# A change to a kernel

A Trainium2 kernel in raw Bass. Each change is traced through the code before it is run; then its result is given, and at the end why.

## The inputs

From the reference program:

~~~python
kernel_name = 'mk_vit_tower_d1_tok_img1024_r4_26cbeb'
~~~

The reference program's inputs, by name, type and shape:

~~~text
x: float32 [32, 3, 112, 112]
L0_tok_W: float32 [256, 768]
L0_tok_b: float32 [256]
L0_attn_w_attn: float32 [256, 768]
L0_attn_w_proj: float32 [256, 256]
L0_attn_lambda_q1: float32 [8]
L0_attn_lambda_q2: float32 [8]
L0_attn_lambda_k1: float32 [8]
L0_attn_lambda_k2: float32 [8]
L0_attn_gamma: float32 [16]
L0_ffn_Wg: float32 [16, 256]
L0_ffn_We_gate: float32 [16, 128, 256]
L0_ffn_We_up: float32 [16, 128, 256]
L0_ffn_We_down: float32 [16, 256, 128]
L0_ffn_Ws_gate: float32 [512, 256]
L0_ffn_Ws_up: float32 [512, 256]
L0_ffn_Ws_down: float32 [256, 512]
L0_ffn_Wsg: float32 [1, 256]
~~~

## The kernel

This version passes the check below. Parts that the changes do not touch are left out, as marked.

~~~python
from contextlib import ExitStack
import concourse.bass as bass
from concourse import mybir
F32 = mybir.dt.float32
F32R = mybir.dt.float32r
BF16 = mybir.dt.bfloat16
I32 = mybir.dt.int32
U32 = mybir.dt.uint32
ALU = mybir.AluOpType
ACT = mybir.ActivationFunctionType
AX = mybir.AxisListType
IMAGES, S, D, PIX = 32, 49, 256, 768
TOK = IMAGES * S
TT = 2 * S
NT = TOK // TT
# ... lines 16 to 24 left out
CHUNK = 4 * S
NCHUNK = TOK // CHUNK
E, TOPK, HID, SH_HID = 16, 2, 128, 512
BLK = 128
NBLK = (TOK * TOPK + E * (BLK - 1)) // BLK
YR = 8
SH = 8 * S
NSH = TOK // SH
SH1 = 2
SB = SH_HID // 128
EGU = E * KD * 2 * HID
WE = EGU + E * D
SGU = SB * KD * 2 * HID
WSH = SGU + SB * D
STG = 1024
# ... lines 40 to 64 left out
def build(nc, xt, wt, tb, wa, wp, gam, lam, wg, we, wsh, cst, out):
    ctx = ExitStack()
    with ctx:
        V, A, T, G, SP = nc.vector, nc.scalar, nc.tensor, nc.gpsimd, nc.sync
        def sem(name):
            return ctx.enter_context(nc.semaphore(name))
# ... lines 71 to 87 left out
        sig = keep("sig", [TT, NT])
        woff = keep("woff", [1, NBLK // 4 + 1, 8], I32)
        one_bf = keep("one_bf", [128, 128], BF16)
        up_bf = keep("up_bf", [128, 128], BF16)
# ... lines 92 to 175 left out
        we_h = la("we_h", [128, WE], F32R)
        we_l = la("we_l", [128, WE], F32R)
        wsh_h = la("wsh_h", [128, WSH], F32R)
        wsh_l = la("wsh_l", [128, WSH], F32R)
# ... lines 180 to 183 left out
        h2r = [la(f"h2r{n}", [TT, D]) for n in range(2)]
        acc = [la(f"acc{n}", [TT, D]) for n in range(2)]
# ... lines 186 to 188 left out
        stg = [ma(f"stg{n}", [128, STG]) for n in range(3)]
# ... lines 190 to 195 left out
        excl = ma("excl", [TT, E, NT])
# ... lines 197 to 201 left out
        slotf = ma("slotf", [TT, E, NT])
# ... lines 203 to 224 left out
        bank = [ctx.enter_context(nc.psum_tensor(f"bank{n}", [128, 512], F32)) for n in range(8)]
# ... lines 226 to 243 left out
        qk_made, part0, rest1, part1, part2 = (sem(n) for n in ("qk_made", "part0", "rest1", "part1", "part2"))
# ... lines 245 to 252 left out
        ao_done, ao_turned, aT_hi, aT_lo, projected = (
            sem(n) for n in ("ao_done", "ao_turned", "aT_hi", "aT_lo", "projected"))
        h2_done, st2_done, mv2_done, ve2_done, ln2_done, q0_done = (
            sem(n) for n in ("h2_done", "st2_done", "mv2_done", "ve2_done", "ln2_done", "q0_done"))
        hn2_kept = sem("hn2_kept")
        newton2, hn2_done, hn2_turned, h2T_done, h2T_hi, h2T_lo = (
            sem(n) for n in ("newton2", "hn2_done", "hn2_turned", "h2T_done", "h2T_hi", "h2T_lo"))
        gated, logit_done = sem("gated"), sem("logit_done")
        h2_out = [sem(f"h2_out{n}") for n in range(2)]
        gate_diff, slots_known, eids_known, weights_known, routing = (
            sem(n) for n in ("gate_diff", "slots_known", "eids_known", "weights_known", "routing"))
        chosen = sem("chosen")
# ... lines 265 to 271 stand in the diff
        acc_out = [sem(f"acc_out{n}") for n in range(2)]
        bx_in = [sem(f"bx_in{n}") for n in range(4)]
        b_turned, b_hi, b_lo, b_gu, b_silu, b_h, b_hturned, b_hhi, b_hlo, b_y, b_ykept = (
            sem("b_" + n) for n in ("turned", "hi", "lo", "gu", "silu", "h", "hturned", "hhi", "hlo", "y", "ykept"))
# ... lines 276 to 280 left out
        def need(eng, s, value):
            if isinstance(value, int) and value <= 0:
                return
            eng.wait_ge(s, value)
# ... lines 285 to 291 stand in the diff
                if begin and q == 0:
                    begin(b)
                for ahead, step in steps:
                    if isinstance(b, int) and not 0 <= b + ahead < count:
                        continue
                    step(b + ahead, (q + ahead) % mod)
            for b in range(-lead, 4):
                turn(b, b % mod)
            with eng.Fori(4 // mod, count // mod - 1) as t:
                for q in range(mod):
                    turn(mod * t + q, q)
            for b in range(count - mod, count + lag):
                turn(b, b % mod)
        def embedding(eng, steps):
            pipeline(eng, steps, NT, 2, 1, 3)
        def blocks(eng, steps, begin=None):
# ... lines 308 to 313 stand in the diff
                    if kind == "half":
                        back = k < lag[0]
                        c_, k_, cc_ = (c - 1, k - lag[0] + 8, 1 - cc) if back else (c, k - lag[0], cc)
                        if not isinstance(c_, int) or 0 <= c_ < NCHUNK:
                            step(c_, k_, cc_)
                    elif kind == "qk":
                        m = k - lag[0]
# ... lines 321 to 327 stand in the diff
            def chunk(c, cc):
                for k in range(8):
                    half(c, k, cc, isinstance(c, int) and c >= NCHUNK - 1)
            chunk(0, 0)
            chunk(1, 1)
# ... lines 333 to 339 stand in the diff
        def _(sp):
            def row(value):
                return value if isinstance(value, int) else sp.snap(value)
            def load_x(i, b):
                r = row(i * 128)
                need(sp, x_lo, i - 1)
                need(sp, x_hi, i - 1)
                sp.dma_start(xr[b][:].rearrange("p k t -> p (k t)"), xt[bass.ds(r, 128), :]).then_inc(x_in[b], 16)
            load_x(0, 0)
            for n in range(WTP):
                cols = slice(n * KP * D // WTP, (n + 1) * KP * D // WTP)
# ... lines 351 to 358 left out
            with sp.Fori(1, NT // 2) as t:
# ... lines 360 to 362 left out
            def load_vx(n, c):
                tile = row(2 * c + n // 2)
                free = row(8 * c - 6 + 2 * n)
# ... lines 366 to 368 left out
                for j in range(2):
                    sp.dma_start(vx[n][49 * j:49 * j + 49, j, :],
                                 vst[r:r + 49, bass.ds(tile, 1), :, :].rearrange("p a b c -> p (a b c)")).then_inc(vx_in[n], 16)
            def stack(c, cc):
                free = row(8 * (c - 1))
                for m in range(4):
                    dst = (Qs, Ks)[m // 2][cc]
                    jj = m % 2
                    made = row(4 * c + m + 1)
                    if m == 0:
                        need(sp, scored, free)
                    sp.wait_ge(part2, made)
                    sp.wait_ge(part1, made)
                    for r, part in enumerate((QPART, KPART)[m // 2]):
                        at_row = SLOT * jj + 8 * r
                        sp.dma_start(dst[at_row:at_row + 8, :, :], parts[:, m, part, :]).then_inc(stacked[cc], 16)
# ... lines 385 to 388 left out
            def chunk(c, cc, last=False):
                if not last:
                    stack(c + 1, 1 - cc)
                for p in range(2):
                    if not (isinstance(c, int) and c == 0):
# ... lines 394 to 397 left out
            def store_h2(pair, b):
                r = row(pair * TT)
                sp.wait_ge(h2_done, pair + 1)
                sp.dma_start(h2_dram[bass.ds(r, TT), :], h2[b][:]).then_inc(h2_out[b], 16)
            chunk(0, 0)
            chunk(1, 1)
            with sp.Fori(1, NCHUNK // 2 - 1) as s:
                chunk(2 * s, 0)
                chunk(2 * s + 1, 1)
            chunk(NCHUNK - 2, 0)
            chunk(NCHUNK - 1, 1, last=True)
            store_h2(NT - 2, 0)
            store_h2(NT - 1, 1)
            sp.wait_ge(logit_done, NT)
# ... lines 412 to 421 stand in the diff
                sp.dma_start(h2r[b][:], h2_dram[bass.ds(r, TT), :]).then_inc(h2_in[b], 16)
            def store_acc(t, b):
                r = row(t * TT)
                sp.wait_ge(sh_acc, t + 1)
                sp.dma_start(acc_dram[bass.ds(r, TT), :], acc[b][:]).then_inc(acc_out[b], 16)
            def shared_tiles(c, last):
                for tt in range(4):
                    if not (last and tt >= 2):
# ... lines 430 to 444 stand in the diff
                sp.dma_start(bx[q][:], slots_x[bass.ds(r, BLK), :]).then_inc(bx_in[q], 16)
            def store_block(b, q):
# ... lines 447 to 463 stand in the diff
                sp.wait_ge(acc_out[par], 16 * (t // 2 + 1))
                need(sp, part_sum, t - 1)
                sp.dma_start(accr[par][:], acc_dram[t * TT:(t + 1) * TT, :]).then_inc(acc_in[par], 16)
            def store_out(t, par):
                sp.wait_ge(fin_done, t + 1)
                sp.dma_start(out[t * TT:(t + 1) * TT, :], fin[par][:]).then_inc(fin_out[par], 16)
# ... lines 470 to 479 stand in the diff
                store_out(t, t % 2)
            sp.wait_ge(fin_out[0], 16 * NT // 2)
            sp.wait_ge(fin_out[1], 16 * NT // 2)
        @block.gpsimd
        def _(pool):
            def split_lo(i, b):
                pool.wait_ge(x_hi, i + 1)
                need(pool, embedded, i - 1)
                G.tensor_tensor(x_l[b][:], xr[b][:], x_h[b][:].bitcast(F32), ALU.subtract).then_inc(x_lo, 1)
            split_lo(0, 0)
            split_lo(1, 1)
            with pool.Fori(1, NT // 2) as t:
                split_lo(2 * t, 0)
                split_lo(2 * t + 1, 1)
            G.memset(zero[:], 0.0).then_inc(pool_init, 1)
            G.memset(three[:], 3.0).then_inc(pool_init, 1)
            G.memset(woff[:], 0).then_inc(pool_init, 1)
            G.memset(vst[:, :, :, 32:VW], 1.0).then_inc(pool_init, 1)
            for n in range(4):
                G.memset(vx[n][:], 0.0).then_inc(pool_init, 1)
            zx = slots_x.rearrange("(n p r) d -> n p (r d)", p=128, r=5)
            def norm_tile(tile, b):
# ... lines 502 to 504 left out
                G.tensor_tensor(sq[:], a, a, ALU.mult).then_inc(sq_done, 1)
                pool.wait_ge(r0_done, tile + 1)
                G.tensor_tensor(nt1[:], r0[:], r0[:], ALU.mult).then_inc(newton, 1)
                pool.wait_ge(newton, 4 * tile + 1)
                G.tensor_tensor(nt2[:], nt1[:], ms2[:], ALU.mult).then_inc(newton, 1)
                pool.wait_ge(newton, 4 * tile + 2)
                G.tensor_tensor(nt3[:], three[:], nt2[:], ALU.subtract).then_inc(newton, 1)
                pool.wait_ge(newton, 4 * tile + 3)
                G.tensor_tensor(rr[:], r0[:], nt3[:], ALU.mult).then_inc(newton, 1)
                pool.wait_ge(newton, 4 * tile + 4)
                need(pool, ao_turned, tile)
                G.tensor_tensor(ao[:].rearrange("p i h d -> p (i h) d"), a,
                                bc(rr[:].unsqueeze(2), [128, 2 * HP, 16]), ALU.mult).then_inc(ao_done, 1)
            pool.wait_ge(pool_init, 8)
            with pool.Fori(0, NZ) as t:
# ... lines 520 to 525 stand in the diff
                for i in range(NT):
                    G.indirect_dma_start(out=slots_x, out_offset=bass.IndirectOffsetOnAxis(ap=slot_u[:, k, i:i + 1], axis=0),
                                         in_=hn2[:, i, :], in_offset=None).then_inc(scattered, 16)
            for q in range(4):
                pool.wait_ge(by_out[q], 16 * NBLK // 4)
            for i in range(NT):
                if i >= YR:
                    pool.wait_ge(fin_done, i - YR + 1)
                for k in range(TOPK):
                    G.indirect_dma_start(out=hn2[:, TOPK * (i % YR) + k, :], out_offset=None, in_=slots_y,
                                         in_offset=bass.IndirectOffsetOnAxis(ap=slot_u[:, k, i:i + 1], axis=0)).then_inc(y_in[i % YR], 16)
        @block.scalar
        def _(act):
            A.preload_act_table_set("natural_log_exp_and_others")
            for n in range(WTP):
                k = slice(n * KP // WTP, (n + 1) * KP // WTP)
                if n == 0:
                    act.wait_ge(x_in[0], 16)
                    A.activation(x_h[0][:], xr[0][:], ACT.Copy).then_inc(x_hi, 1)
                act.wait_ge(wt_in[n], 16)
                A.activation(wt_h[:, k], wraw[:].rearrange("p (k n) -> p k n", k=KP)[:, k], ACT.Copy).then_inc(wt_hi, 1)
            def split_x(i, b):
                if isinstance(i, int) and i == 0:
# ... lines 549 to 551 left out
                A.activation(x_h[b][:], xr[b][:], ACT.Copy).then_inc(x_hi, 1)
            def split_wa(i, b):
                if isinstance(i, int) and i == 2:
                    act.wait_ge(wa_in, 16)
                    A.activation(wa_h[:], war[:], ACT.Copy).then_inc(wa_hi, 1)
            def guess(i, b):
                act.wait_ge(h_var, i + 1)
                A.activation(ln1[b][:], ve1[b][:], ACT.Ln).then_inc(h_ln, 1)
                act.wait_ge(h_ln, i + 1)
                need(act, h_newton, 3 * i - 3)
                A.activation(y1[b][:], ln1[b][:], ACT.Exp, scale=-0.5).then_inc(h_guess, 1)
            def keep_hT(i, b):
                act.wait_ge(hn_turned, i + 1)
                A.activation(hT_h[:, :, bass.ds(i * TT, TT)],
                             bank[4 + b][:, 0:KD * TT].rearrange("p (k t) -> p k t", k=KD), ACT.Copy).then_inc(hT_hi, 1)
            embedding(act, [(1, split_x), (-1, guess), (-3, keep_hT), (0, split_wa)])
            act.wait_ge(lam_b, 1)
            A.activation(laml[:], lam2[:], ACT.Exp).then_inc(lam_c, 1)
            act.wait_ge(wp_g, 1)
            A.activation(wp_h[:], wpg[:], ACT.Copy).then_inc(wp_hi, 1)
# ... lines 572 to 576 left out
            def part_1(c, m, cc):
                act.wait_ge(rest1, 4 * c + m + 1)
                A.activation(parts[:, m, 1, :], rest[m % 2][:], ACT.Copy).then_inc(part1, 1)
# ... lines 580 to 583 left out
            for i in range(NT):
                act.wait_ge(v_made, i + 1)
                A.activation(vst[:, i, :, 0:32], bank[4 + i % 2][0:TT, 0:D].rearrange("p (h n) -> p h n", h=HP),
                             ACT.Copy).then_inc(v_kept, 1)
            def exp_half(c, k, cc):
# ... lines 589 to 591 left out
                A.activation(PT[b][:].rearrange("p a t -> p (a t)"), bank[2 + b][0:TT, :], ACT.Exp).then_inc(exped, 1)
            def post(what, tile, b, c, k):
                if what == "R":
                    act.wait_ge(ms2_done, tile + 1)
                    A.activation(lnr[:], ms2[:], ACT.Ln).then_inc(ln_done, 1)
                    act.wait_ge(ln_done, tile + 1)
                    need(act, newton, 4 * tile)
                    A.activation(r0[:], lnr[:], ACT.Exp, scale=-0.5).then_inc(r0_done, 1)
                elif what == "A":
                    act.wait_ge(ao_turned, tile + 1)
                    need(act, projected, tile)
                    A.activation(aT_h[:], bank[6 + b][:, 0:256].rearrange("p (i j t) -> p j i t", i=2, j=2)[:, :, :, 0:S],
                                 ACT.Copy).then_inc(aT_hi, 1)
                elif what == "P":
                    act.wait_ge(ve2_done, tile + 1)
                    A.activation(ln2[:], ve2[:], ACT.Ln).then_inc(ln2_done, 1)
                    act.wait_ge(ln2_done, tile + 1)
                    need(act, newton2, 3 * tile)
                    A.activation(q0[:], ln2[:], ACT.Exp, scale=-0.5).then_inc(q0_done, 1)
                elif what == "N":
# ... lines 612 to 614 left out
                    A.activation(h2T[:].rearrange("p k t -> p (k t)"), bank[6 + b][:, 0:KD * TT], ACT.Copy).then_inc(h2T_done, 1)
                    A.activation(hn2[:, bass.ds(tile, 1), :].rearrange("p a n -> p (a n)"), hn2w[b][:], ACT.Copy).then_inc(hn2_kept, 1)
                    act.wait_ge(h2T_done, tile + 1)
                    A.activation(hn2T_h[:, :, bass.ds(tile * TT, TT)], h2T[:], ACT.Copy).then_inc(h2T_hi, 1)
                elif what == "G":
                    act.wait_ge(gated, tile + 1)
# ... lines 621 to 647 stand in the diff
                act.wait_ge(b_turned, b + 1)
                need(act, b_gu, b - 1)
                A.activation(bxT_h[par][:].rearrange("p k t -> p (k t)"), bank[par][:, 0:D], ACT.Copy).then_inc(b_hi, 1)
            def block_silu(b, q):
# ... lines 652 to 654 left out
                A.activation(bsg[par][:], bank[2 + par][:, 0:HID], ACT.Silu).then_inc(b_silu, 1)
            def block_hhi(b, q):
                par = q % 2
                act.wait_ge(b_hturned, b + 1)
                need(act, b_y, b - 1)
                A.activation(bhT_h[par][:], bank[4 + par][:, 0:BLK], ACT.Copy).then_inc(b_hhi, 1)
            def block_keep(b, q):
                act.wait_ge(b_y, b + 1)
# ... lines 663 to 669 stand in the diff
            for n in range(WTP):
                k = slice(n * KP // WTP, (n + 1) * KP // WTP)
                dve.wait_ge(wt_hi, n + 1)
                V.tensor_tensor(wt_l[:, k], wraw[:].rearrange("p (k n) -> p k n", k=KP)[:, k],
                                wt_h[:, k].bitcast(F32), ALU.subtract).then_inc(wt_lo, 1)
            dve.wait_ge(small_in, 64)
            def h_of(i):
                return h[:, bass.ds(i, 1), :].rearrange("p a n -> p (a n)")
            def embed_out(i, b):
                dve.wait_ge(embedded, i + 1)
                V.tensor_tensor(h_of(i), bank[6 + b][0:TT, 0:D], bias[:], ALU.add).then_inc(h_done, 1)
# ... lines 681 to 688 left out
            def variance(i, b):
                dve.wait_ge(h_aggr, i + 1)
                V.tensor_scalar(ve1[b][:], mv1[b][:, 1:2], EPS, None, ALU.add).then_inc(h_var, 1)
# ... lines 692 to 694 left out
            def newton_b(i, b):
                dve.wait_ge(h_newton, 3 * i + 1)
                V.tensor_scalar(yn1[b][:], yx1[b][:], -0.5, 1.5, ALU.mult, ALU.add).then_inc(h_newton, 1)
# ... lines 698 to 700 left out
            def norm(i, b):
                dve.wait_ge(h_newton, 3 * i + 3)
                need(dve, hn_turned, i - 1)
                V.tensor_scalar(hn[b][:], h_of(i), mv1[b][:, 0:1], rs1[b][:], ALU.subtract, ALU.mult).then_inc(hn_done, 1)
            def keep_lo(i, b):
                dve.wait_ge(hT_hi, i + 1)
                V.tensor_tensor(hT_l[:, :, bass.ds(i * TT, TT)],
                                bank[4 + b][:, 0:KD * TT].rearrange("p (k t) -> p k t", k=KD),
                                hT_h[:, :, bass.ds(i * TT, TT)].bitcast(F32), ALU.subtract).then_inc(hT_lo, 1)
            def split_wa(i, b):
                if isinstance(i, int) and i == 2:
                    dve.wait_ge(wa_hi, 1)
                    V.tensor_tensor(wa_l[:], war[:], wa_h[:].bitcast(F32), ALU.subtract).then_inc(wa_lo, 1)
# ... lines 714 to 717 left out
            V.tensor_reduce(lam2[:], lamt[:], AX.X, ALU.add).then_inc(lam_b, 1)
            dve.wait_ge(lam_c, 1)
            V.tensor_tensor(lamd[:], laml[:, 1:2], laml[:, 0:1], ALU.subtract).then_inc(lam_d, 1)
            dve.wait_ge(lam_d, 1)
            V.tensor_scalar(neglam[:], lamd[:], -LAMBDA_INIT, None, ALU.add).then_inc(lam_e, 1)
# ... lines 723 to 727 left out
            V.tensor_copy(one_bf[:], cs[:, C_ONE:C_ONE + 128]).then_inc(init_done, 1)
            V.tensor_copy(up_bf[:], cs[:, C_UP:C_UP + 128]).then_inc(init_done, 1)
            dve.wait_ge(wp_hi, 1)
            V.tensor_tensor(wp_l[:], wpg[:], wp_h[:].bitcast(F32), ALU.subtract).then_inc(wp_lo, 1)
            def qk_rest(c, m, cc):
                dve.wait_ge(part0, 4 * c + m + 1)
                V.scalar_tensor_tensor(rest[m % 2][:], bank[6 + m % 2][:, 0:CHUNK], 0.125 if m < 2 else 1.0, parts[:, m, 0, :],
                                       ALU.mult, ALU.subtract).then_inc(rest1, 1)
            def part_2(c, m, cc):
                dve.wait_ge(part1, 4 * c + m + 1)
                V.tensor_tensor(parts[:, m, 2, :], rest[m % 2][:], parts[:, m, 1, :], ALU.subtract).then_inc(part2, 1)
# ... lines 739 to 748 left out
            def centre(c, k, cc):
# ... lines 750 to 752 left out
                V.tensor_tensor(Sm[b][:].rearrange("p m (j s) -> p (m j) s", j=2), s3,
                                bc(smax[b][:].unsqueeze(2), [128, 8, S]), ALU.subtract).then_inc(centred, 1)
# ... lines 755 to 767 left out
            def difference(c, k, cc):
# ... lines 769 to 772 left out
                V.scalar_tensor_tensor(att[tb_][:, img, 4 * b:4 * b + 4, :], o4[:, :, 1, :], neglam[:, 0:1], o4[:, :, 0, :],
                                       ALU.mult, ALU.add).then_inc(att_done, 1)
            def post(what, tile, b, c, k):
                if what == "R":
                    dve.wait_ge(sq_done, tile + 1)
                    V.tensor_reduce(ms[:], sq[:], AX.X, ALU.add).then_inc(ms_done, 1)
                    dve.wait_ge(ms_done, tile + 1)
                    V.tensor_scalar(ms2[:], ms[:], 1.0 / 16.0, EPS, ALU.mult, ALU.add).then_inc(ms2_done, 1)
                elif what == "A":
                    dve.wait_ge(aT_hi, tile + 1)
                    V.tensor_tensor(aT_l[:], bank[6 + b][:, 0:256].rearrange("p (i j t) -> p j i t", i=2, j=2)[:, :, :, 0:S],
                                    aT_h[:].bitcast(F32), ALU.subtract).then_inc(aT_lo, 1)
                elif what == "P":
                    dve.wait_ge(projected, tile + 1)
                    need(dve, h2_out[b], 8 * tile - 8 * b)
                    V.tensor_tensor(h2[b][:], bank[7 - b][0:TT, 0:D], h_of(tile), ALU.add).then_inc(h2_done, 1)
                    dve.wait_ge(h2_done, tile + 1)
# ... lines 790 to 794 left out
                    V.tensor_scalar(ve2[:], mv2[:, 1:2], EPS, None, ALU.add).then_inc(ve2_done, 1)
                elif what == "n":
# ... lines 797 to 799 left out
                    V.tensor_scalar(q2[:], q1[:], -0.5, 1.5, ALU.mult, ALU.add).then_inc(newton2, 1)
# ... lines 801 to 805 left out
                    V.tensor_scalar(hn2w[b][:], h2[b][:], mv2[:, 0:1], rs2[:],
                                    ALU.subtract, ALU.mult).then_inc(hn2_done, 1)
                elif what == "N":
                    dve.wait_ge(h2T_hi, tile + 1)
                    tok = bass.ds(tile * TT, TT)
                    V.tensor_tensor(hn2T_l[:, :, tok], h2T[:], hn2T_h[:, :, tok].bitcast(F32), ALU.subtract).then_inc(h2T_lo, 1)
            attention(dve, ("half", 0, row_max), ("half", 3, row_sums), ("half", 0, centre), ("half", 3, normalise),
                      ("qk", 1, part_2), ("qk", 0, qk_rest), ("post", post), ("half", 3, difference))
# ... lines 814 to 818 left out
            def link(ins):
                done[0] += 1
                ins.then_inc(routing, 1)
                dve.wait_ge(routing, done[0])
# ... lines 823 to 828 left out
            V.tensor_tensor(dl[:], mx8[:, :, 1], mx8[:, :, 0], ALU.subtract).then_inc(gate_diff, 1)
            done[0] += NT
            dve.wait_ge(routing, done[0])
            link(V.tensor_copy(ixf[:], ix8[:, :, 0:TOPK].rearrange("p i k -> p k i")))
            iota = cs[0:TT, C_IOTA:C_IOTA + E]
            for k in range(TOPK):
# ... lines 835 to 841 stand in the diff
            link(V.tensor_scalar(cnts[:], cnt[:], 7, None, ALU.logical_shift_right))
# ... lines 843 to 849 stand in the diff
                link(V.tensor_reduce(slotr[:, k], slotf[:].rearrange("p e i -> p i e"), AX.X, ALU.add))
            V.tensor_copy(slot_u[:], slotr[:]).then_inc(slots_known, 1)
            link(V.tensor_tensor(ecmp[:], bc(cumb[0:1, :].unsqueeze(1), [1, NBLK, E]),
                                 bc(cs[0:1, C_BLK:C_BLK + NBLK].unsqueeze(2), [1, NBLK, E]), ALU.is_le))
            link(V.tensor_reduce(esum[:], ecmp[:], AX.X, ALU.add))
            link(V.tensor_scalar(eid[:].rearrange("p a b -> p (a b)"), esum[:], float(E - 1), None, ALU.min))
            nq = NBLK // 4
            V.tensor_scalar(woff[:, 0:nq, 0:4], eid[:], float(KD * 2 * HID), None, ALU.mult).then_inc(eids_known, 1)
            V.tensor_scalar(woff[:, 1:nq + 1, 4:6], eid[:, :, 2:4], float(D), float(EGU), ALU.mult, ALU.add).then_inc(eids_known, 1)
            V.tensor_scalar(woff[:, 0:nq, 6:8], eid[:, :, 0:2], float(D), float(EGU), ALU.mult, ALU.add).then_inc(eids_known, 1)
            dve.wait_ge(e_exp, 2)
            link(V.tensor_scalar(ed1[:], ed[:], 1.0, None, ALU.add))
            link(V.reciprocal(w1[:], ed1[:]))
# ... lines 863 to 897 stand in the diff
                dve.wait_ge(b_hi, b + 1)
                V.tensor_tensor(bxT_l[par][:].rearrange("p k t -> p (k t)"), bank[par][:, 0:D],
                                bxT_h[par][:].rearrange("p k t -> p (k t)").bitcast(F32), ALU.subtract).then_inc(b_lo, 1)
# ... lines 901 to 905 left out
            def block_hlo(b, q):
                par = q % 2
                dve.wait_ge(b_hhi, b + 1)
                V.tensor_tensor(bhT_l[par][:], bank[4 + par][:, 0:BLK], bhT_h[par][:].bitcast(F32), ALU.subtract).then_inc(b_hlo, 1)
            blocks(dve, [(1, block_lo), (0, block_h), (-1, block_hlo)])
            def combine(t):
                par, y = t % 2, TOPK * (t % YR)
                dve.wait_ge(acc_in[par], 16 * (t // 2 + 1))
                dve.wait_ge(y_in[t % YR], 32 * (t // YR + 1))
                need(dve, fin_done, t - 1)
                V.scalar_tensor_tensor(psum1[par][:], hn2[:, y, :], w1[:, t:t + 1], accr[par][:], ALU.mult, ALU.add).then_inc(part_sum, 1)
                dve.wait_ge(part_sum, t + 1)
# ... lines 918 to 926 stand in the diff
        def _(pe):
            def product(out, pairs):
                n = 3 * len(pairs)
                for m, (lh, ll, rh, rl) in enumerate(pairs):
                    for q, (a, b) in enumerate(((lh, rh), (lh, rl), (ll, rh))):
                        last = T.matmul(out, a, b, start=(3 * m + q == 0), stop=(3 * m + q == n - 1))
                return last
            def embed(i, b):
                pe.wait_ge(x_lo, i + 1)
                need(pe, h_done, i - 1)
                for k in range(KP):
                    if isinstance(i, int) and i == 0 and k % (KP // WTP) == 0:
                        pe.wait_ge(wt_lo, k // (KP // WTP) + 1)
                    xh, xl, wh, wl = x_h[b][:, k, :], x_l[b][:, k, :], wt_h[:, k, :], wt_l[:, k, :]
                    for q, (lhs, rhs) in enumerate(((xh, wh), (xh, wl), (xl, wh))):
                        last = T.matmul(bank[6 + b][0:TT, 0:D], lhs, rhs, start=(k == 0 and q == 0), stop=(k == KP - 1 and q == 2))
                last.then_inc(embedded, 1)
            def turn_hn(i, b):
# ... lines 945 to 947 left out
                for k in range(KD):
                    last = T.transpose(bank[4 + b][:, k * TT:(k + 1) * TT], hn[b][:, k * 128:(k + 1) * 128], ident[0:TT, 0:TT])
# ... lines 950 to 953 left out
            def qk(c, m, cc):
                need(pe, rest1, 4 * c + m - 1)
                need(pe, (h2_done, h2T_done, aT_lo, h2_done)[m], 2 * c + (-4, -4, -3, -3)[m])
                tok = bass.ds(c * CHUNK, CHUNK)
# ... lines 958 to 962 left out
            for i in range(NT):
                need(pe, v_kept, i - 1)
                tok = slice(i * TT, (i + 1) * TT)
# ... lines 966 to 971 left out
            def scores(c, k, cc):
# ... lines 973 to 976 left out
                for m in range(8):
                    for jj in range(2):
                        r = slice(SLOT * jj, SLOT * jj + 8 * PARTS)
                        q = 8 * b + m
                        last = T.matmul(bank[b][SLOT * jj:SLOT * jj + S, m * S:(m + 1) * S], Qs[cc][r, q, n * S:(n + 1) * S],
                                        Ks[cc][r, q, n * S:(n + 1) * S], start=False, stop=(m == 7), skip_group_check=True)
                last.then_inc(scored, 1)
            def turn(c, k, cc):
# ... lines 985 to 987 left out
                for m in range(4):
                    last = T.transpose(bank[2 + b][0:TT, m * 128:(m + 1) * 128], Sm[b][:, m, :], ident)
                last.then_inc(turned, 1)
            def weigh(c, k, cc):
# ... lines 992 to 995 left out
                for m in range(4):
                    h0 = (4 * b + m) * VW
                    last = T.matmul(bank[4 + b][:, m * 2 * VW:(m + 1) * 2 * VW].rearrange("p (j n) -> p j n", j=2), PT[b][:, m, :],
                                    vx[n][:, :, h0:h0 + VW], start=True, stop=True)
                last.then_inc(weighed, 1)
            def post(what, tile, b, c, k):
                made = 4 * (c + 1) + min(k, 4) if not isinstance(c, int) else min(4 * (c + 1) + min(k, 4), 4 * NCHUNK)
# ... lines 1003 to 1017 stand in the diff
                    pe.wait_ge(hn2_done, tile + 1)
                    need(pe, logit_done, tile)
                    for k_ in range(KD):
                        end = T.transpose(bank[6 + b][:, k_ * TT:(k_ + 1) * TT], hn2w[b][:, k_ * 128:(k_ + 1) * 128], ident[0:TT, 0:TT])
# ... lines 1022 to 1062 stand in the diff
                par = q % 2
                pe.wait_ge(bx_in[q], 4 * b + 16 - 4 * q)
                need(pe, b_lo, b - 1)
                for k in range(KD):
                    last = T.transpose(bank[par][:, k * BLK:(k + 1) * BLK], bx[q][:, k * 128:(k + 1) * 128], ident)
                last.then_inc(b_turned, 1)
            offsets = [T.alloc_register(f"offset{n}") for n in range(8)]
            at = [None] * 8
            def expert_weights(b):
                T.load(offsets, woff[:].rearrange("p a n -> p (a n)")[0:1, bass.ds(2 * b, 8)])
                for n in range(8):
                    low, high = (0, (E - 1) * KD * 2 * HID) if n < 4 else (0, EGU + (E - 1) * D)
                    at[n] = T.snap(offsets[n], min_val=low, max_val=high)
            def block_gu(b, q):
                par = q % 2
                e = at[q]
                pe.wait_ge(b_lo, b + 1)
                need(pe, b_h, b - 1)
                product(bank[2 + par][:, 0:2 * HID], [(bxT_h[par][:, k, :], bxT_l[par][:, k, :],
                                                       we_h[:, bass.ds(e + k * 2 * HID, 2 * HID)],
                                                       we_l[:, bass.ds(e + k * 2 * HID, 2 * HID)])
                                                      for k in range(KD)]).then_inc(b_gu, 1)
            def block_hturn(b, q):
# ... lines 1086 to 1088 left out
                T.transpose(bank[4 + par][:, 0:BLK], bh[par][:], ident).then_inc(b_hturned, 1)
            def block_down(b, q):
                par = q % 2
                e = at[4 + (q + 2) % 4]
                pe.wait_ge(b_hlo, b + 1)
                need(pe, b_ykept, b - 1)
                product(bank[6 + par][:, 0:D], [(bhT_h[par][:], bhT_l[par][:], we_h[:, bass.ds(e, D)],
# ... lines 1096 to 1102 stand in the diff
    import concourse.bacc as bacc
    from concourse import mybir as mb
    from concourse.bass_utils import run_bass_kernel_spmd
    a = {k: np.asarray(v) for k, v in inputs.items()}
# ... lines 1107 to 1112 left out
    sgu = np.concatenate([a["L0_ffn_Ws_gate"].reshape(SB, HID, D), a["L0_ffn_Ws_up"].reshape(SB, HID, D)], axis=1)
    def gate_up(w):
        return w.reshape(w.shape[0], 2 * HID, KD, 128).transpose(3, 0, 2, 1).reshape(128, -1)
    arrays = {
        "xt": x.transpose(2, 1, 0, 3).reshape(NT * 128, KP * TT),
        "wt": a["L0_tok_W"].T.reshape(KP, 128, D).transpose(1, 0, 2).reshape(128, KP * D),
# ... lines 1119 to 1123 left out
        "wg": np.concatenate([a["L0_ffn_Wg"], a["L0_ffn_Wsg"]]).T.reshape(KD, 128, E + 1).transpose(1, 0, 2),
        "we": np.concatenate([gate_up(gu), a["L0_ffn_We_down"].transpose(2, 0, 1).reshape(HID, -1)], axis=1),
# ... lines 1126 to 1135 left out
~~~

## The check

Each version is built for the chip and then run in the instruction-level simulator with its race detector on. The run must end, and the outputs must be finite and agree with the reference within bounds. A version can fail by a data race, a semaphore race, a deadlock, NaN or inf, wrong values, a read of memory that it has not written, or a refusal by the build. The simulator fills memory that was never written with NaN and refuses most reads of bytes that still belong to an earlier tile. The race detector takes semaphore waits and drains, with what follows from them, as order. Queue order serves between TensorE's matmuls and transposes, except in the row-tile case below; on another engine it does not order a compute instruction's write after an earlier compute instruction's read, whatever the distance. It also counts as data races, when nothing orders them, two engines on one PSUM bank and 32-partition quadrant, reads included; two matmuls from different row tiles of one tiling mode into one bank and quadrant; and two Pool instructions in which different Q7 cores both read or both write the same 16 partitions, the cores being counted from each operand's start partition. A wait on an engine's compute instruction covers its earlier compute instructions. Most reads of SBUF or PSUM bytes last written under another tensor's name are refused, padding included.

## Change 1, to the kernel above

~~~diff
--- before.py
+++ after.py
@@ -265,7 +265,7 @@
         counted, e_exp = sem("counted"), sem("e_exp")
         scattered = sem("scattered")
         stg_in = [sem(f"stg_in{n}") for n in range(3)]
-        w_hi, w_lo = sem("w_hi"), sem("w_lo")
+        wsh_hi, wsh_lo, w_hi, w_lo = (sem(n) for n in ("wsh_hi", "wsh_lo", "w_hi", "w_lo"))
         sh_g, sh_u, sh_silu, sh_h, sh_hi, sh_lo, sh_y, sh_acc = (
             sem(n) for n in ("sh_g", "sh_u", "sh_silu", "sh_h", "sh_hi", "sh_lo", "sh_y", "sh_acc"))
         h2_in = [sem(f"h2_in{n}") for n in range(2)]
@@ -285,7 +285,7 @@
         NZ = NBLK * BLK // (128 * 5)
         assert NZ == NT // 2
         NW, NS = WE // STG, WSH // STG
-        SPLITS = ((0, 1), (2,), (3, 4), (5,))
+        SPLITS, TILE_SPLITS = ((0,), (1,), (2,), (3,)), ((4,), (5,), (), ())
         assert NW == SH1 * 6
         def pipeline(eng, steps, count, mod, lead, lag, begin=None):
             def turn(b, q):
@@ -308,6 +308,8 @@
             pipeline(eng, steps, NBLK, 4, 1, 2, begin)
         POSTS = (("N", -3),), (("A", -2),), (("P", -2),), (("n", -2), ("G", -3), ("R", -1)), \
             (("N", -2),), (("A", -1),), (("P", -1),), (("n", -1), ("G", -2), ("R", 0))
+        LAST_POSTS = (("N", -3),), (("A", -2),), (("P", -2), ("R", -1)), (("n", -2), ("G", -3)), \
+            (("N", -2), ("A", -1)), (("P", -1),), (("n", -1), ("G", -2)), (("N", -1), ("G", -1))
         def attention(eng, *steps):
             def half(c, k, cc, last):
                 for kind, *lag, step in steps:
@@ -321,7 +323,7 @@
                         if 0 <= m < 4 and not last:
                             step(c + 1, m, 1 - cc)
                     else:
-                        for what, ahead in POSTS[k]:
+                        for what, ahead in (LAST_POSTS if isinstance(c, int) and c == NCHUNK else POSTS)[k]:
                             tile = 2 * c + ahead
                             if not isinstance(tile, int) or 0 <= tile < NT:
                                 step(what, tile, ahead % 2, c, k)
@@ -333,7 +335,7 @@
             with eng.Fori(1, NCHUNK // 2 - 1) as s:
                 chunk(2 * s, 0)
                 chunk(2 * s + 1, 1)
-            for c in range(NCHUNK - 2, NCHUNK + 2):
+            for c in range(NCHUNK - 2, NCHUNK + 1):
                 chunk(c, c % 2)
         block = ctx.enter_context(nc.Block())
         @block.sync
@@ -412,10 +414,14 @@
             sp.wait_ge(h2T_lo, NT)
             for b in range(2):
                 sp.wait_ge(h2_out[b], 16 * NT // 2)
-            def stage(n, b, weights, at):
-                at = row(at)
-                need(sp, w_lo, n - 2)
-                sp.dma_start(stg[b][:], weights[:, bass.ds(at, STG)]).then_inc(stg_in[b], 16)
+            def stage(n, b, weights):
+                sp.dma_start(stg[b][:], weights[:, n * STG:(n + 1) * STG]).then_inc(stg_in[b], 16)
+            def stage_expert(n):
+                if n < 3:
+                    sp.wait_ge(wsh_lo, n + 1)
+                else:
+                    sp.wait_ge(w_lo, n - 2)
+                stage(n, n % 3, we)
             def load_h2r(t, b):
                 r = row(t * TT)
                 need(sp, sh_acc, t - 1)
@@ -430,15 +436,19 @@
                         load_h2r(4 * c + tt + 2, tt % 2)
                     store_acc(4 * c + tt, tt % 2)
             for n in range(NS):
-                stage(n, n, wsh, n * STG)
+                stage(n, n, wsh)
             load_h2r(0, 0)
             load_h2r(1, 1)
             for n in range(3):
-                stage(NS + n, n, we, n * STG)
+                stage_expert(n)
             for c in range(SH1):
-                for n in range(NW // SH1 * c + 3, min(NW // SH1 * (c + 1) + 3, NW)):
-                    stage(NS + n, n % 3, we, n * STG)
-                shared_tiles(c, False)
+                for n in range(NW // SH1 * c + 3, min(NW // SH1 * (c + 1) + 1, NW)):
+                    stage_expert(n)
+                for tt in range(4):
+                    load_h2r(4 * c + tt + 2, tt % 2)
+                    if tt < 2 and NW // SH1 * (c + 1) + 1 + tt < NW:
+                        stage_expert(NW // SH1 * (c + 1) + 1 + tt)
+                    store_acc(4 * c + tt, tt % 2)
             def load_block(b, q):
                 r = row(b * BLK)
                 need(sp, b_turned, b - 3)
@@ -447,17 +457,17 @@
                 r = row(b * BLK)
                 sp.wait_ge(b_ykept, b + 1)
                 sp.dma_start(slots_y[bass.ds(r, BLK), :], by[q][:]).then_inc(by_out[q], 16)
-            sp.wait_ge(w_lo, NS + NW)
+            sp.wait_ge(w_lo, NW)
             sp.wait_ge(scattered, 16 * TOPK * NT)
             for b in range(6):
                 load_block(b, b % 4)
             for b in range(2):
                 store_block(b, b)
                 load_block(b + 6, (b + 6) % 4)
-            with sp.Fori(0, (NBLK - 8) // 4) as t:
-                for q in range(4):
-                    store_block(4 * t + 2 + q, (2 + q) % 4)
-                    load_block(4 * t + 8 + q, q)
+            with sp.Fori(0, (NBLK - 8) // 8) as t:
+                for q in range(8):
+                    store_block(8 * t + 2 + q, (2 + q) % 4)
+                    load_block(8 * t + 8 + q, q % 4)
             for b in range(NBLK - 6, NBLK):
                 store_block(b, b % 4)
             def load_acc(t, par):
@@ -470,10 +480,10 @@
             load_acc(0, 0)
             load_acc(1, 1)
             for c in range(SH1, NSH):
-                shared_tiles(c, c == NSH - 1)
                 for t in range(4 * (c - SH1), 4 * (c - SH1) + 4):
                     load_acc(t + 2, t % 2)
                     store_out(t, t % 2)
+                shared_tiles(c, c == NSH - 1)
             for t in range(4 * (NSH - SH1), NT):
                 if t + 2 < NT:
                     load_acc(t + 2, t % 2)
@@ -520,6 +530,10 @@
                 G.dma_start(zx[bass.ds(t, 1)].rearrange("a p n -> (a p) n"), zero[:]).then_inc(zeroed, 16)
                 norm_tile(2 * t, 0)
                 norm_tile(2 * t + 1, 1)
+            for n in range(NS):
+                pool.wait_ge(wsh_hi, n + 1)
+                G.tensor_tensor(wsh_l[:, n * STG:(n + 1) * STG], stg[n][:], wsh_h[:, n * STG:(n + 1) * STG].bitcast(F32),
+                                ALU.subtract).then_inc(wsh_lo, 1)
             pool.wait_ge(slots_known, 1)
             pool.wait_ge(zeroed, 16 * NZ)
             for k in range(TOPK):
@@ -621,27 +635,30 @@
                     A.activation(logits[:, bass.ds(tile, 1), :].rearrange("p a n -> p (a n)"),
                                  bank[7 - b][0:TT, 0:E + 1], ACT.Copy).then_inc(logit_done, 1)
             attention(act, ("qk", 0, part_0), ("half", 1, exp_half), ("qk", 0, part_1), ("post", post))
+            for n in range(NS):
+                act.wait_ge(stg_in[n], 16)
+                A.activation(wsh_h[:, n * STG:(n + 1) * STG], stg[n][:], ACT.Copy).then_inc(wsh_hi, 1)
             act.wait_ge(gate_diff, 1)
             A.activation(ed[:], dl[:], ACT.Exp).then_inc(e_exp, 1)
             A.activation(ez[:], logits[:, :, E], ACT.Exp, scale=-1.0).then_inc(e_exp, 1)
-            def split_hi(n, b, dst):
-                act.wait_ge(stg_in[b], 16 * ((n - b) // 3 + 1) if isinstance(n, int) else 16 * (n + 1))
-                A.activation(dst, stg[b][:], ACT.Copy).then_inc(w_hi, 1)
-            for n in range(NS):
-                split_hi(n, n, wsh_h[:, n * STG:(n + 1) * STG])
+            def split_expert(n):
+                act.wait_ge(stg_in[n % 3], 32 + 16 * (n // 3))
+                A.activation(we_h[:, n * STG:(n + 1) * STG], stg[n % 3][:], ACT.Copy).then_inc(w_hi, 1)
             def shared_chunk(c, split):
                 for b in range(SB):
                     u = SB * c + b
                     act.wait_ge(sh_g, u + 1)
-                    act.wait_ge(sh_h, u)
+                    need(act, sh_h, u)
                     A.activation(sgl[:], bank[(2 * b) % 4][:, 0:SH], ACT.Silu).then_inc(sh_silu, 1)
+                    for j in (SPLITS[b] if split else ()):
+                        split_expert(NW // SH1 * c + j)
                     act.wait_ge(sh_h, u + 1)
-                    act.wait_ge(sh_y, 4 * c)
+                    need(act, sh_y, 4 * c)
                     A.activation(hs_h[:, b, :], hs[:], ACT.Copy).then_inc(sh_hi, 1)
-                    for j in (SPLITS[b] if split else ()):
-                        act.wait_ge(stg_in[j % 3], 32 * c + 32 + 16 * (j // 3))
-                        A.activation(we_h[:, bass.ds((NW // SH1 * c + j) * STG, STG)], stg[j % 3][:], ACT.Copy).then_inc(w_hi, 1)
-            with act.Fori(0, SH1) as c:
+                for tt in range(4):
+                    for j in (TILE_SPLITS[tt] if split else ()):
+                        split_expert(NW // SH1 * c + j)
+            for c in range(SH1):
                 shared_chunk(c, True)
             def block_hi(b, q):
                 par = q % 2
@@ -663,7 +680,7 @@
                 need(act, by_out[q], 4 * b - 4 * q)
                 A.activation(by[q][:], bank[6 + q % 2][:, 0:D], ACT.Copy).then_inc(b_ykept, 1)
             blocks(act, [(1, block_hi), (0, block_silu), (-1, block_hhi), (-2, block_keep)])
-            with act.Fori(SH1, NSH) as c:
+            for c in range(SH1, NSH):
                 shared_chunk(c, False)
         @block.vector
         def _(dve):
@@ -835,7 +852,7 @@
                 link(V.tensor_tensor(oh[:, k], bc(iota.unsqueeze(2), [TT, E, NT]), bc(ixf[:, k:k + 1, :], [TT, E, NT]), ALU.is_equal))
             V.tensor_tensor(both[:], oh[:, 0], oh[:, 1], ALU.add).then_inc(chosen, 1)
             dve.wait_ge(counted, 1)
-            tot = bank[1][0:TT, 0:E * NT]
+            tot = bank[7][0:TT, 0:E * NT]
             link(V.tensor_tensor_scan(cuminc[:].rearrange("p e i -> p (e i)"), cs[0:TT, C_RESET:C_RESET + E * NT], tot, 0.0, ALU.mult, ALU.add))
             link(V.tensor_tensor(excl[:].rearrange("p e i -> p (e i)"), cuminc[:].rearrange("p e i -> p (e i)"), tot, ALU.subtract))
             link(V.tensor_scalar(cnt[:], cuminc[:, :, NT - 1], float(BLK - 1), None, ALU.add))
@@ -843,7 +860,7 @@
             link(V.tensor_copy(nblk[:], cnts[:]))
             link(V.tensor_tensor_scan(cumb[:], cs[0:TT, C_ONE:C_ONE + E], nblk[:], 0.0, ALU.mult, ALU.add))
             link(V.tensor_tensor(base[:], cumb[:], nblk[:], ALU.subtract))
-            link(V.tensor_tensor(slotf[:].rearrange("p e i -> p (e i)"), bank[0][0:TT, 0:E * NT], excl[:].rearrange("p e i -> p (e i)"), ALU.add))
+            link(V.tensor_tensor(slotf[:].rearrange("p e i -> p (e i)"), bank[6][0:TT, 0:E * NT], excl[:].rearrange("p e i -> p (e i)"), ALU.add))
             link(V.scalar_tensor_tensor(slot2[:], bc(base[:].unsqueeze(2), [TT, E, NT]), float(BLK), slotf[:], ALU.mult, ALU.add))
             for k in range(TOPK):
                 link(V.tensor_tensor(slotf[:], oh[:, k], slot2[:], ALU.mult))
@@ -863,35 +880,36 @@
             V.tensor_tensor(w2[:], w1[:], ed[:], ALU.mult).then_inc(weights_known, 1)
             link(V.tensor_scalar(ez1[:], ez[:], 1.0, None, ALU.add))
             V.reciprocal(sig[:], ez1[:]).then_inc(weights_known, 1)
-            for n in range(NS):
+            def split_expert(n):
                 dve.wait_ge(w_hi, n + 1)
-                V.tensor_tensor(wsh_l[:, n * STG:(n + 1) * STG], stg[n][:], wsh_h[:, n * STG:(n + 1) * STG].bitcast(F32),
+                V.tensor_tensor(we_l[:, n * STG:(n + 1) * STG], stg[n % 3][:], we_h[:, n * STG:(n + 1) * STG].bitcast(F32),
                                 ALU.subtract).then_inc(w_lo, 1)
             dve.wait_ge(weights_known, 2)
-            def shared_chunk(c, split):
+            def shared_chunk(c, split, beside=None):
                 for b in range(SB):
                     u = SB * c + b
                     dve.wait_ge(sh_silu, u + 1)
                     dve.wait_ge(sh_u, u + 1)
-                    dve.wait_ge(sh_hi, u)
-                    dve.wait_ge(sh_lo, u)
+                    need(dve, sh_hi, u)
+                    need(dve, sh_lo, u)
                     V.tensor_tensor(hs[:], sgl[:], bank[(2 * b + 1) % 4][:, 0:SH], ALU.mult).then_inc(sh_h, 1)
+                    for j in (SPLITS[b] if split else ()):
+                        split_expert(NW // SH1 * c + j)
+                    if beside:
+                        beside(b)
                     dve.wait_ge(sh_hi, u + 1)
-                    dve.wait_ge(sh_y, 4 * c)
+                    need(dve, sh_y, 4 * c)
                     V.tensor_tensor(hs_l[:, b, :], hs[:], hs_h[:, b, :].bitcast(F32), ALU.subtract).then_inc(sh_lo, 1)
-                    for j in (SPLITS[b] if split else ()):
-                        n = NW // SH1 * c + j
-                        dve.wait_ge(w_hi, NS + n + 1)
-                        V.tensor_tensor(we_l[:, bass.ds(n * STG, STG)], stg[j % 3][:], we_h[:, bass.ds(n * STG, STG)].bitcast(F32),
-                                        ALU.subtract).then_inc(w_lo, 1)
                 for tt in range(4):
+                    for j in (TILE_SPLITS[tt] if split else ()):
+                        split_expert(NW // SH1 * c + j)
                     t = 4 * c + tt
                     dve.wait_ge(sh_y, t + 1)
                     dve.wait_ge(h2_in[tt % 2], 32 * c + 16 * (tt // 2) + 16)
-                    dve.wait_ge(acc_out[tt % 2], 32 * c + 16 * (tt // 2))
-                    V.scalar_tensor_tensor(acc[tt % 2][:], bank[4 + tt % 2][0:TT, 0:D], sig[:, bass.ds(t, 1)], h2r[tt % 2][:],
+                    need(dve, acc_out[tt % 2], 32 * c + 16 * (tt // 2))
+                    V.scalar_tensor_tensor(acc[tt % 2][:], bank[4 + tt % 2][0:TT, 0:D], sig[:, t:t + 1], h2r[tt % 2][:],
                                            ALU.mult, ALU.add).then_inc(sh_acc, 1)
-            with dve.Fori(0, SH1) as c:
+            for c in range(SH1):
                 shared_chunk(c, True)
             def block_lo(b, q):
                 par = q % 2
@@ -918,9 +936,7 @@
                 need(dve, fin_out[par], 16 * (t // 2))
                 V.scalar_tensor_tensor(fin[par][:], hn2[:, y + 1, :], w2[:, t:t + 1], psum1[par][:], ALU.mult, ALU.add).then_inc(fin_done, 1)
             for c in range(SH1, NSH):
-                shared_chunk(c, False)
-                for t in range(4 * (c - SH1), 4 * (c - SH1) + 4):
-                    combine(t)
+                shared_chunk(c, False, beside=lambda b: combine(4 * (c - SH1) + b))
             for t in range(4 * (NSH - SH1), NT):
                 combine(t)
         @block.tensor
@@ -1003,15 +1019,14 @@
                 if what == "A":
                     pe.wait_ge(ao_done, tile + 1)
                     pe.wait_ge(rest1, made)
+                    need(pe, h2_done, tile)
                     for i in range(2):
                         end = T.transpose(bank[6 + b][:, i * 128:(i + 1) * 128], ao[:, i, :, :].rearrange("p h d -> p (h d)"), ident)
                     end.then_inc(ao_turned, 1)
                 elif what == "P":
                     pe.wait_ge(aT_lo, tile + 1)
-                    if b == 0:
-                        pe.wait_ge(rest1, made)
-                    else:
-                        need(pe, h2T_done, tile)
+                    pe.wait_ge(rest1, made)
+                    need(pe, h2T_done, tile)
                     product(bank[7 - b][0:TT, 0:D], [(aT_h[:, j].rearrange("p i t -> p (i t)"), aT_l[:, j].rearrange("p i t -> p (i t)"), wp_h[:, j, :], wp_l[:, j, :])
                                                      for j in range(2)]).then_inc(projected, 1)
                 elif what == "N":
@@ -1022,41 +1037,38 @@
                     end.then_inc(hn2_turned, 1)
                 elif what == "G":
                     pe.wait_ge(h2T_done, tile + 1)
-                    if b == 0:
-                        pe.wait_ge(aT_lo, min(tile + 2, NT) if isinstance(tile, int) else tile + 2)
-                    else:
+                    pe.wait_ge(aT_lo, min(tile + 2, NT) if isinstance(tile, int) else tile + 2)
+                    if b == 1:
                         pe.wait_ge(rest1, made)
+                        pe.wait_ge(h2_done, tile + 1)
                     for k_ in range(KD):
                         end = T.matmul(bank[7 - b][0:TT, 0:E + 1], h2T[:, k_, :], wg_sb[:, k_, :], start=(k_ == 0), stop=(k_ == KD - 1))
                     end.then_inc(gated, 1)
-            attention(pe, ("qk", 0, qk), ("post", post), ("half", 0, scores), ("half", 1, turn), ("half", 2, weigh))
+            attention(pe, ("half", 0, scores), ("qk", 0, qk), ("half", 1, turn), ("post", post), ("half", 2, weigh))
             pe.wait_ge(chosen, 1)
             rhs = both[:].rearrange("p e i -> p (e i)")
-            T.matmul(bank[0][0:TT, 0:E * NT], up_bf[0:TT, 0:TT], rhs, start=True, stop=True)
-            T.matmul(bank[1][0:TT, 0:E * NT], one_bf[0:TT, 0:TT], rhs, start=True, stop=True).then_inc(counted, 1)
-            pe.wait_ge(slots_known, 1)
-            pe.wait_ge(w_lo, NS)
+            T.matmul(bank[6][0:TT, 0:E * NT], up_bf[0:TT, 0:TT], rhs, start=True, stop=True)
+            T.matmul(bank[7][0:TT, 0:E * NT], one_bf[0:TT, 0:TT], rhs, start=True, stop=True).then_inc(counted, 1)
+            pe.wait_ge(wsh_lo, NS)
             def shared_chunk(c):
-                tok = bass.ds(c * SH, SH)
+                tok = slice(c * SH, (c + 1) * SH)
                 for b in range(SB):
                     for half_, (s_, free) in enumerate(((sh_g, sh_silu), (sh_u, sh_h))):
-                        pe.wait_ge(free, SB * c + max(b - 1, 0))
+                        need(pe, free, SB * c + max(b - 1, 0))
                         cols = [slice((b * KD + k) * 2 * HID + half_ * HID, (b * KD + k) * 2 * HID + (half_ + 1) * HID) for k in range(KD)]
                         product(bank[(2 * b + half_) % 4][:, 0:SH], [(wsh_h[:, cols[k]], wsh_l[:, cols[k]], hn2T_h[:, k, tok], hn2T_l[:, k, tok])
                                                                      for k in range(KD)]).then_inc(s_, 1)
                 for tt in range(4):
                     t = 4 * c + tt
                     pe.wait_ge(sh_lo, SB * c + SB)
-                    if tt >= 2:
-                        pe.wait_ge(sh_acc, t - 1)
-                    else:
-                        pe.wait_ge(sh_acc, 4 * c)
+                    need(pe, sh_acc, t - 1 if tt >= 2 else 4 * c)
                     product(bank[4 + tt % 2][0:TT, 0:D], [(hs_h[:, b, tt * TT:(tt + 1) * TT], hs_l[:, b, tt * TT:(tt + 1) * TT],
                                                            wsh_h[:, SGU + b * D:SGU + (b + 1) * D], wsh_l[:, SGU + b * D:SGU + (b + 1) * D])
                                                           for b in range(SB)]).then_inc(sh_y, 1)
-            with pe.Fori(0, SH1) as c:
+            for c in range(SH1):
                 shared_chunk(c)
-            pe.wait_ge(w_lo, NS + NW)
+            pe.wait_ge(w_lo, NW)
+            pe.wait_ge(slots_known, 1)
             pe.wait_ge(eids_known, 3)
             pe.wait_ge(sh_acc, 4 * SH1)
             def block_turn(b, q):
@@ -1096,7 +1108,7 @@
                                                  we_l[:, bass.ds(e, D)])]).then_inc(b_y, 1)
             blocks(pe, [(1, block_turn), (0, block_gu), (-1, block_hturn), (-2, block_down)], begin=expert_weights)
             pe.wait_ge(b_hlo, NBLK)
-            with pe.Fori(SH1, NSH) as c:
+            for c in range(SH1, NSH):
                 shared_chunk(c)
 def kernel(**inputs):
     import numpy as np
~~~

### Trace

1. The hunks in order:
- Semaphores: adds `wsh_hi` and `wsh_lo`.
- `SPLITS` becomes one piece per b, and `TILE_SPLITS` is added.
- `LAST_POSTS` is added, used when `c == NCHUNK`, and the attention tail shrinks from 4 chunks to 3.
- SP staging: `stage`, `stage_expert`, their order among the `h2r` loads, the wait `w_lo >= NW`, the block loop unrolled to 8, and load_acc/store_out moved before shared_tiles.
- Pool: computes `wsh_l` from `stg` and `wsh_h`.
- ACT: the `wsh_h` split comes before `gate_diff`, `split_expert` is added, and loops become Python loops.
- DVE: `tot` moves to bank 7 and the prefix to bank 6; `split_expert` and `beside` are added.
- PE: more waits in posts A, P and G; scores move before qk; counting goes to banks 6 and 7; `slots_known` moves later; loops become Python loops.

2. Sizes. TOK = 1568, TT = 98, NT = 16, CHUNK = 196, NCHUNK = 8, NBLK = 5168 // 128 = 40. With KD = 256 / 128 = 2 (its line is left out), WE = 8192 + 4096 = 12288 and NW = 12. SB = 4, WSH = 2048 + 1024 = 3072, NS = 3. NSH = 4. `NW == SH1 * 6` gives 12 = 12.

3. Post coverage at c = 8, where tile = 16 + ahead:
- k=0: N13
- k=1: A14
- k=2: P14, R15
- k=3: n14, G13
- k=4: N14, A15
- k=5: P15
- k=6: n15, G14
- k=7: N15, G15

The old table gave R15 at k=3, and N15 and G15 in chunk 9. No tile is lost, so dropping chunk 9 leaves no step out. What moved is R15, from k=3 to k=2.

4. Does the "half" tail still complete? For c = 8 and lag 3, `back = k < lag[0]` gives c_ = 7 and k_ = k + 5. So k=0, 1, 2 run halves 5, 6, 7 of chunk 7. From k=3 on, c_ = 8 fails `c_ < NCHUNK`. The last difference, difference(7, 7), therefore runs at turn (8, 2).

5. Is R15 placed after difference(7, 7) on the Vector queue? The step tuple of DVE is `("half", 3, row_sums)`, `("half", 0, centre)`, `("half", 3, normalise)`, the two qk steps, `("post", post)`, and last `("half", 3, difference)`. `half` walks `steps` in that order inside one k. At turn (8, 2), post runs first, with P14 and then R15. Only afterwards does difference(7, 7) run. The diff leaves this tuple alone.

6. What does R15 wait for? DVE's R branch begins `dve.wait_ge(sq_done, tile + 1)`, i.e. `sq_done >= 16`. The only printed increment is in Pool's `norm_tile`, `G.tensor_tensor(sq[:], a, a, ALU.mult).then_inc(sq_done, 1)`, once per tile. The sixteenth is norm_tile(15), called as `norm_tile(2 * t + 1, 1)` at t = 7.

7. What does norm_tile(15) need? It squares the attention output of tile 15. The difference step writes `att[tb_][:, img, 4 * b:4 * b + 4, :]` and increments `att_done`. Eight halves per chunk serve two tiles, with two images per tile and two half sets of heads per image. Tile 14 takes halves 0 to 3 and tile 15 takes halves 4 to 7, so difference(7, 7) writes the second head group of the second image of tile 15. The front of `norm_tile` is left out (lines 502 to 504). An engine crossing from DVE to Pool needs a semaphore there, and the increment made for this data is `att_done`, whose 64th arrives only with difference(7, 7).

8. Could the old placement show that the wait is weaker? The steady table has R for tile 2c-1 at k=3, one turn after difference(c-1, 7) at k=2. It has R for tile 2c at k=7, one turn after difference(c, 3) at k=6. Both sit at the first turn after the tile's last difference, which agrees with a wait on all four halves. If Pool did not wait for the last half, the kernel before the change would read `att` while DVE writes it, and that version passes the race detector.

9. Following the cycle. DVE stands at R15 with `sq_done` = 15. Pool stands in norm_tile(15) with `att_done` = 63. The 64th is behind DVE's own wait in its in-order stream. The sequencer of an engine takes its instructions in order, and the Trainium skill describes the Vector queue as strict FIFO, so difference(7, 7) cannot pass the wait. ACT's R15 waits for `ms2_done >= 16` and stops too. PE passes weigh(7, 7) at k=1 of chunk 8, which frees nothing on DVE, and stops at A15 on `ao_done >= 16`. No engine can supply the missing increment.

10. Remaining changes, briefly. LAST_POSTS on PE: A15 at k=4 needs `h2_done >= 15`, made by DVE's P14 at k=2; that P14 precedes R15, so this wait could close. G14 needs `aT_lo >= min(16, 16)`, from A15 at k=4, before G14 at k=6. These add no second cycle in the order of the table.

11. Staging. stage_expert(0..2) waits for `wsh_lo` 1..3, i.e. Pool has read that buffer, and Pool has waited for `wsh_hi`, so the ACT read is also over. ACT's `split_expert(n)` waits for 32 + 16 * (n // 3): n = 0 gives 32 (wsh plus one expert load), n = 11 gives 80, which is five loads per buffer. SP waits `w_lo >= n - 2` before refilling. At c = 0, pieces 3..6 go out before the tiles, then 7 and 8; at c = 1, 9 and 10 go first, then 11. ACT consumes 0..5 in c = 0 and 6..11 in c = 1. No piece is asked for before an independent issue point that SP reaches.

12. Block loop. 8 preloaded plus 4 trips of 8 makes 40. The last trip t = 3 loads 32..39 and stores 26..33, then the tail stores 34..39. The buffer of store 8t+2+q is (2+q) % 4, which matches b % 4.

13. Counting banks. PE writes banks 6 and 7 after `chosen`, which follows DVE's gate work on the logits, and the logits come after ACT has read the last G result. DVE reads them after `counted`. No conflict shows.

14. Weighing. The cycle of steps 5 to 9 is independent of timing: R15 at k=2 precedes difference(7, 7) in the same Vector stream, and R15 depends on it through Pool. It is met in the attention tail, before the staging, counting and block changes. The one unseen link is Pool's wait at the head of norm_tile, and without such a wait the earlier version would race. The forecast is a deadlock.

Verdict before the run: it deadlocks (chance of passing: 4 in 100).

### Result

The version deadlocked.

~~~text
DeadlockException: Deadlock detected!
simulate(): machine quiescent with 8 timeline(s) still parked — deadlock:
  Core 0: DVE waits for PL, PL waits for DVE.
  The program has branches, so an instruction said to be still to come may never run.
  Core 0: DVE is stuck at I-3925 (TensorReduce, kernel.py:795): sq_done (Sem160) is 15 and must be >= 16. PL I-959 (TensorTensor, kernel.py:515) adds 1 on each pass of its loop, and PL is stuck in that loop at I-984; 1 more instruction would add to it.
  Core 0: PL is stuck at I-984 (EventSemaphore, just before kernel.py:515): att_done (Sem159) is 63 and must be >= 64. DVE I-3930 (TensorScalarPtr, kernel.py:790) would add 1, but comes 3 instructions after I-3925, where DVE is stuck.
  Core 0: PE is stuck at I-6962 (EventSemaphore, just before kernel.py:1036): hn2_done (Sem179) is 14 and must be >= 15. DVE I-3940 (TensorScalarPtr, kernel.py:823) would add 1, but comes 8 instructions after I-3925, where DVE is stuck; 1 more instruction would add to it.
  Core 0: ACT is stuck at I-2064 (Activation, kernel.py:610): ms2_done (Sem162) is 15 and must be >= 16. DVE I-3927 (TensorScalarPtr, kernel.py:797) would add 1, but comes 1 instruction after I-3925, where DVE is stuck.
  Core 0: SP is stuck at I-548 (DMACopy, kernel.py:403): h2_done (Sem171) is 15 and must be >= 16. DVE I-3947 (TensorTensor, kernel.py:805) would add 1, but comes 12 instructions after I-3925, where DVE is stuck.
~~~

## Trying a fix

Steps 5 and 9 found this cycle: DVE waits for `sq_done` 16 in R15, Pool for `att_done` 64, three instructions behind that wait. PE's `hn2_done` wait is N14, ahead of A15. A repair must put R15 after difference(7, 7), so its entry belongs at k=3.

~~~diff
--- before.py
+++ after.py
@@ -309,5 +309,5 @@
         POSTS = (("N", -3),), (("A", -2),), (("P", -2),), (("n", -2), ("G", -3), ("R", -1)), \
             (("N", -2),), (("A", -1),), (("P", -1),), (("n", -1), ("G", -2), ("R", 0))
-        LAST_POSTS = (("N", -3),), (("A", -2),), (("P", -2), ("R", -1)), (("n", -2), ("G", -3)), \
+        LAST_POSTS = (("N", -3),), (("A", -2),), (("P", -2),), (("n", -2), ("G", -3), ("R", -1)), \
             (("N", -2), ("A", -1)), (("P", -1),), (("n", -1), ("G", -2)), (("N", -1), ("G", -1))
         def attention(eng, *steps):
~~~

At k=3 DVE has issued difference(7, 7), so `att_done` reaches 64, Pool supplies `sq_done` 16, and R15 completes before A15 at k=4. The order n, G, R is that of `POSTS`. The shortened tail stays whole, without chunk 9. The remaining risk is a second fault in the staging, shared-expert or combine code, which the deadlock kept from running; the recount of their waits shows none. Chance of passing: 89 in 100.

The patched version passed the check.

The run confirms that R15 at k=3 ends the deadlock and that no second fault shows in the simulator; the patched version was not run on a chip. The patch cures the fault and adds no wait. It gives up only the earlier turn of R15; the tail without chunk 9 and the rest of the change stay. In Vector's tuple, `("half", 3, difference)` ahead of `("post", post)` would also put R15 after difference(7, 7), but that order was not run. No run tested the other hunks alone.

## Why change 1 failed

The deciding rule comes from the code and the message: a wait in an in-order stream cannot depend on a later instruction of that stream. The Trainium skill's PSUM page calls the Vector queue strict FIFO, and its page on hangs names unsatisfiable semaphore waits as a cause. The kernel before the change was protected by `POSTS`, which has R for the odd tile at k=3. A chip would hang too (not run).

The trace in hindsight. Steps 5 to 7 decided it.

Step 3 is false in "What moved is R15". A15, P15, n15 and G14 also moved one turn earlier, from k=5, 6, 7 and 7 to k=4, 5, 6 and 6. Step 5 leaves out `("half", 0, row_max)`, the first entry of Vector's tuple, which does not change the order of post and difference.

Step 9 is false in "stops at A15 on `ao_done >= 16`". At k=4 `("N", -2)` comes before `("A", -1)`, so PE stops at N14.

Step 11 is false in "9 and 10 go first, then 11". `range(9, 12)` issues 9, 10 and 11 together before the tiles of c = 1.

Steps 7 and 8 inferred Pool's wait from left-out lines; the message confirms it. The pass of the patched version settles, for the simulator, what steps 10 to 13 left open.

To carry over. When a drain schedule of a software pipeline is compacted, follow each wait of every moved step, for data or for a free buffer, through the other engines. Every instruction of the step's own engine on which it depends must sit earlier in that engine's stream, counting the order of steps within one turn.
